# A change to a kernel

A Trainium2 kernel in raw Bass. Each change is traced through the code before it is run; then its result is given, and at the end why.

## The inputs

From the reference program:

~~~python
kernel_name = 'mk_decoder_postln_d2_seqx_r4_0d7c41'
~~~

The reference program's inputs, by name, type and shape:

~~~text
x: float32 [4, 512, 256]
ctx_1024: float32 [4, 1601, 256]
mask_BxS2_bk0: bool [4, 1601]
L0_attn_Wqkv: float32 [256, 768]
L0_attn_bqkv: float32 [768]
L0_attn_Wout: float32 [256, 256]
L0_attn_bout: float32 [256]
L0_attn_omega: float32 [2, 16, 16, 32]
L0_attn_quad_nodes: float32 [2]
L0_attn_quad_weights: float32 [2]
L0_xattn_W: float32 [256, 512]
L0_xattn_b: float32 [256]
L0_ffn_Wr: float32 [256, 8]
L0_ffn_br: float32 [8]
L0_ffn_ln_g: float32 [256]
L0_ffn_ln_b: float32 [256]
L0_ffn_W1: float32 [8, 256, 1024]
L0_ffn_b1: float32 [8, 1024]
L0_ffn_W2: float32 [8, 1024, 256]
L0_ffn_b2: float32 [8, 256]
L1_attn_in_proj_weight: float32 [3072, 256]
L1_attn_in_proj_bias: float32 [3072]
L1_attn_out_proj_weight: float32 [256, 1024]
L1_attn_out_proj_bias: float32 [256]
L1_xattn_kv_gate: float32 []
L1_xattn_gamma_media: float32 [256]
L1_xattn_beta_media: float32 [256]
L1_xattn_gamma_lat: float32 [256]
L1_xattn_beta_lat: float32 [256]
L1_xattn_Wq: float32 [256, 512]
L1_xattn_Wk: float32 [256, 512]
L1_xattn_Wv: float32 [256, 512]
L1_xattn_Wout: float32 [512, 256]
L1_ffn_gate_w: float32 [256, 8]
L1_ffn_w1: float32 [8, 256, 1024]
L1_ffn_b1: float32 [8, 1024]
L1_ffn_w2: float32 [8, 1024, 256]
L1_ffn_b2: float32 [8, 256]
~~~

## The kernel

This version passes the check below. Parts that the changes do not touch are left out, as marked.

~~~python
from contextlib import ExitStack
import numpy as np
import concourse.bass as bass
from concourse import mybir
F32 = mybir.dt.float32
F32R = mybir.dt.float32r
I32 = mybir.dt.int32
U32 = mybir.dt.uint32
U8 = mybir.dt.uint8
ALU = mybir.AluOpType
ACT = mybir.ActivationFunctionType
AX_X = mybir.AxisListType.X
P = 128
B, S, D = 4, 512, 256
KD = D // P
J = S // P
T = B * J
LN_EPS = 1e-5
E, F = 8, 1024
# ... lines 20 to 25 left out
def layer0_attention(nc, sc, g):
    ctx = ExitStack()
    numbers = g["a_sems"] = []
    with ctx:
        def sb(name, shape, dt=F32):
            return ctx.enter_context(nc.sbuf_tensor("a_" + name, shape, dt))
        def sem(name):
            s = ctx.enter_context(nc.semaphore("a_" + name))
            numbers.append(s.num)
            return s
# ... lines 36 to 77 left out
        mv = sb("mv", [P, 4, 2])
        ve = sb("ve", [P, 4])
        rs = sb("rs", [P, 4])
# ... lines 81 to 110 left out
        def uses(g_, place):
            b, s = g_ // J + 1, g_ % J
            made = []
# ... lines 114 to 197 left out
        def _(pool):
            n = [0]
            def link(ins):
                n[0] += 1
                ins.then_inc(pchain, 1)
                pool.wait_ge(pchain, n[0])
# ... lines 204 to 208 left out
            nc.gpsimd.tensor_scalar(fscale[:, 3:4], nodes[:, 0:1], 0.0, 2.0, ALU.max, ALU.mult).then_inc(consts, 1)
            nc.gpsimd.tensor_scalar(fscale[:, 1:2], nodes[:, 0:1], -1.0, None, ALU.mult).then_inc(consts, 1)
            nc.gpsimd.tensor_scalar(fscale[:, 2:3], nodes[:, 1:2], 0.0, 1.0 / M0, ALU.max, ALU.mult).then_inc(consts, 1)
            pool.wait_ge(consts, 5)
            nc.gpsimd.tensor_tensor(fscale[:, 0:1], fscale[:, 3:4], g["half"][:], ALU.pow).then_inc(consts, 1)
            def square(t):
# ... lines 215 to 217 left out
                nc.gpsimd.tensor_tensor(sq[:, t % 2, :], qk[:, t % J, :], qk[:, t % J, :], ALU.mult).then_inc(squared, 1)
            def scale(t):
# ... lines 220 to 223 left out
            def residual_input(b):
# ... lines 225 to 227 left out
                nc.gpsimd.tensor_tensor(x, x, bout[:, None, :].to_broadcast([P, J, D]), ALU.add).then_inc(xres_ready, 1)
            def rstd(i, t, mv_ready, ready):
                at = 2 * i + t % 2
                pool.wait_ge(mv_ready, t + 1)
                link(nc.gpsimd.tensor_scalar(ve[:, at:at + 1], mv[:, at, 1:2], LN_EPS, None, ALU.add))
                nc.gpsimd.tensor_tensor(rs[:, at:at + 1], ve[:, at:at + 1], g["mhalf"][:], ALU.pow).then_inc(ready, 1)
# ... lines 234 to 258 left out
        def _(act):
# ... lines 260 to 292 left out
            def turned(dst):
                turns[0] += 1
                act.wait_ge(turn_done, turns[0])
                nc.scalar.copy(dst[:], PS[:, TURN, 0:D].rearrange("p (k n) -> p k n", k=KD)).then_inc(turn_moved, 1)
# ... lines 297 to 315 left out
        def _(dve):
            n = [0]
            wides, outs = [0], [0]
            def token(ins):
                n[0] += 1
                ins.then_inc(chain, 1)
                return n[0]
            def link(ins):
                dve.wait_ge(chain, token(ins))
            def mean(b, k):
# ... lines 326 to 329 left out
                nc.vector.reduce_sum(csum[:, k:k + 1], ctxT[:], AX_X).then_inc(mean_ready, 1)
# ... lines 331 to 359 left out
            def clip(use):
# ... lines 361 to 370 left out
                nc.vector.tensor_scalar(dst, dst, fscale[:, 2:3], None, ALU.mult).then_inc(q_ready, 1)
# ... lines 372 to 405 left out
            def statistics(i, t, r, ready):
                at = 2 * i + t % 2
                link(nc.vector.bn_stats(bn[:, at, :], r))
                nc.vector.bn_aggr(mv[:, at, :], bn[:, at, :]).then_inc(ready, 1)
            def first_residual(t):
# ... lines 411 to 416 left out
                nc.vector.tensor_tensor(r, PS[:, OUT, 0:D], X[:, t, :], ALU.add).then_inc(out_read, 1)
                dve.wait_ge(out_read, outs[0])
                statistics(0, t, r, mv1_ready)
            def second_residual(t):
# ... lines 421 to 426 left out
                nc.vector.tensor_tensor(r, PS[:, OUT, 0:D], x1pb[:, t % 2, :], ALU.add).then_inc(out_read, 1)
                dve.wait_ge(out_read, outs[0])
                statistics(1, t, r, mv2_ready)
            def first_norm(t):
# ... lines 431 to 435 left out
                nc.vector.tensor_scalar(x1[:, t % 2, :], r1[:, t % 2, :], mv[:, at, 0:1], rs[:, at:at + 1],
                                        ALU.subtract, ALU.mult).then_inc(x1_ready, 1)
            def second_norm(t):
                dve.wait_ge(rs2_ready, t + 1)
                at = 2 + t % 2
                nc.vector.tensor_scalar(X[:, t, :], r2[:, t % 2, :], mv[:, at, 0:1], rs[:, at:at + 1],
                                        ALU.subtract, ALU.mult).then_inc(x2_ready, 1)
            def logits(t):
                outs[0] += 1
                dve.wait_ge(out_done, outs[0])
                nc.vector.tensor_tensor(LG[:, t, :], PS[:, OUT, 0:E], brt[:], ALU.add).then_inc(out_read, 1)
            def context(b):
                outs[0] += 1
                dve.wait_ge(out_done, outs[0])
                nc.vector.tensor_tensor(pb[:, b % 2, :], PS[:, OUT, 0:D], bx[:], ALU.add).then_inc(out_read, 1)
# ... lines 451 to 497 left out
        def _(pe):
            turns, wides, outs = [0], [0], [0]
            def fill(use):
# ... lines 501 to 515 left out
                elif kind == "f":
# ... lines 517 to 520 left out
                    half, at = p // 4, slice(64 * (p % 4 // 2), 64 * (p % 4 // 2) + 64)
# ... lines 522 to 531 left out
            def scores(t, k):
                b, first, pair = t // J, t % J // 2 * 2, 4 * (t % 2)
# ... lines 534 to 551 left out
            def weigh(t):
                b, first, pair = t // J, t % J // 2 * 2, 4 * (t % 2)
                later = first > 0
                if t >= 1:
                    pe.wait_ge(av_moved, t)
                if later:
                    pe.wait_ge(wide_read, WIDE_USE["S", b] + 1)
                pe.wait_ge(zeroed, 3)
                pe.wait_ge(masked, 2 * ROUNDS * (t + 1))
                for h in range(2):
                    def out(i, c):
                        return PS[32 * i:32 * i + HW0, AV, 2 * P * h + c:2 * P * (h + 1)]
                    for i in range(4):
                        nc.tensor.matmul(out(i, 0), v1[:, b % 2, first, 2 * (pair + i) + h, :], even[:, h, i, :],
                                         start=True, stop=False)
                    if later:
                        for i in range(4):
                            nc.tensor.matmul(out(i, 0), state[:, pair + i, h, :],
                                             qfT[:, b % 2, pair + i, first * P:(first + 2) * P], start=False, stop=False)
                    for i in range(4):
                        mm = nc.tensor.matmul(out(i, P), v1[:, b % 2, first + 1, 2 * (pair + i) + h, :], odd[:, h, i, :],
                                              start=False, stop=True)
                mm.then_inc(av_done, 1)
# ... lines 575 to 667 left out
        def sb(name, shape, dt=F32):
            return ctx.enter_context(nc.sbuf_tensor("f%d_%s" % (layer, name), shape, dt))
        def sem(name):
            return ctx.enter_context(nc.semaphore("f%d_%s" % (layer, name)))
# ... lines 672 to 688 left out
def dispatch(nc, g, layer, slot, tile_expert, gates, load_expert, b1, b2, b_loaded):
# ... lines 690 to 695 left out
    with ctx:
        def sb(name, shape, dt=F32):
            return ctx.enter_context(nc.sbuf_tensor("d%d_%s" % (layer, name), shape, dt))
        def sem(name):
            return ctx.enter_context(nc.semaphore("d%d_%s" % (layer, name)))
        before = sb("before", [P, P])
# ... lines 702 to 720 left out
        at = sb("at", [P, TC, E])
# ... lines 722 to 727 left out
        stats_ready, rs_ready, xn_done, xn_ready = sem("stats_ready"), sem("rs_ready"), sem("xn_done"), sem("xn_ready")
        if layer == 0:
# ... lines 730 to 733 left out
            mv = sb("mv", [P, T, 2])
            rs = sb("rs", [P, T])
# ... lines 736 to 747 left out
        def _(pool):
# ... lines 749 to 759 left out
            if layer == 0:
                pool.wait_ge(stats_ready, T)
                nc.gpsimd.tensor_scalar(rs[:], mv[:, :, 1], LN_EPS, None, ALU.add).then_inc(rs_ready, 1)
                pool.wait_ge(rs_ready, 1)
                nc.gpsimd.tensor_tensor(rs[:], rs[:], g["mhalf"][:].to_broadcast([P, T]), ALU.pow).then_inc(rs_ready, 1)
# ... lines 765 to 775 left out
        def _(act):
            act.wait_ge(ex_in, 1)
            if C == 1:
                nc.scalar.activation(ex[:], ex[:], ACT.Exp).then_inc(ex_done, 1)
            else:
                nc.scalar.activation(gd[:], gd[:], ACT.Exp).then_inc(ex_done, 1)
        @block.vector
        def _(dve):
            n = [0]
            def link(ins):
                n[0] += 1
                ins.then_inc(chain, 1)
                dve.wait_ge(chain, n[0])
            dve.wait_ge(consts, 6)
            link(nc.vector.tensor_scalar(less[:], iotaf[:, 0:E], -100.0, None, ALU.add))
            for c in range(C):
                src = LG if c == 0 else lg2
                link(nc.vector.reduce_max(top[:, c, :], src[:], AX_X))
                link(nc.vector.tensor_tensor(eq[:], src[:], top[:, c, :, None].to_broadcast([P, T, E]), ALU.is_equal))
                link(nc.vector.tensor_scalar(cand[:], eq[:], -100.0, None, ALU.mult))
                link(nc.vector.tensor_tensor(cand[:], cand[:], iotaf[:, None, 0:E].to_broadcast([P, T, E]), ALU.add))
                link(nc.vector.tensor_reduce(low[:], cand[:], AX_X, ALU.min))
                ins = nc.vector.tensor_tensor(oh[:, :, c, :], less[:, None, :].to_broadcast([P, T, E]),
                                              low[:, :, None].to_broadcast([P, T, E]), ALU.is_equal)
                if c < C - 1:
                    link(ins)
                    link(nc.vector.tensor_scalar(lg2[:], oh[:, :, c, :], -1e30, None, ALU.mult))
                    link(nc.vector.tensor_tensor(lg2[:], lg2[:], LG[:], ALU.add))
                else:
                    ins.then_inc(oh_ready, 1)
            if C == 1:
                nc.vector.tensor_tensor(ex[:], LG[:], top[:, 0, :, None].to_broadcast([P, T, E]),
# ... lines 808 to 810 left out
            if layer == 0:
                for t in range(T):
                    nc.vector.bn_stats(bn[:, t, :], X[:, t, :]).then_inc(bchain, 1)
                for t in range(T):
                    dve.wait_ge(bchain, t + 1)
                    nc.vector.bn_aggr(mv[:, t, :], bn[:, t, :]).then_inc(stats_ready, 1)
            dve.wait_ge(ex_done, 1)
            if C == 1:
                link(nc.vector.reduce_sum(gd[:], ex[:], AX_X))
                link(nc.vector.reciprocal(gates[:, :, 0], gd[:]))
            else:
                link(nc.vector.tensor_scalar(low[:], gd[:], 1.0, None, ALU.add))
                link(nc.vector.reciprocal(gates[:, :, 0], low[:]))
                link(nc.vector.tensor_tensor(gates[:, :, 1], gates[:, :, 0], gd[:], ALU.mult))
# ... lines 825 to 828 left out
            link(nc.vector.tensor_tensor_scan(flat(cum), flat(again), flat(tot), 0.0, ALU.mult, ALU.add))
            link(nc.vector.tensor_scalar(slotf[:, 0:T], iotaf[:, 0:T], float(P), None, ALU.mult))
            link(nc.vector.tensor_tensor(more[:], cum[:, :, TC - 1:TC].to_broadcast([P, E, T]),
                                         slotf[:, None, 0:T].to_broadcast([P, E, T]), ALU.is_gt))
            link(nc.vector.reduce_sum(ntile[:], more[:], AX_X))
            link(nc.vector.tensor_tensor_scan(tend[:], ones[:, 0:E], ntile[:], 0.0, ALU.mult, ALU.add))
            link(nc.vector.tensor_tensor(row0[:], tend[:], ntile[:], ALU.subtract))
            link(nc.vector.tensor_scalar(row0[:], row0[:], float(P), None, ALU.mult))
            link(nc.vector.tensor_tensor(base[:], cum[:], tot[:], ALU.subtract))
            link(nc.vector.tensor_tensor(base[:], base[:], row0[:, :, None].to_broadcast([P, E, TC]), ALU.add))
            link(nc.vector.tensor_tensor(at[:], PS[:, 0, 0:TC * E].rearrange("p (n e) -> p n e", e=E),
                                         base[:].rearrange("p e n -> p n e"), ALU.add))
            link(nc.vector.tensor_tensor(at[:], at[:], oh[:].rearrange("p t c e -> p (t c) e"), ALU.mult))
            link(nc.vector.reduce_sum(slotf[:], at[:], AX_X))
            nc.vector.tensor_copy(slot[:], slotf[:]).then_inc(slot_ready, 1)
            if layer == 0:
                dve.wait_ge(rs_ready, 2)
                dve.wait_ge(ln_loaded, 32)
                for t in range(T):
                    link(nc.vector.tensor_scalar(xn[:, t, :], X[:, t, :], mv[:, t, 0:1], rs[:, t:t + 1],
                                                 ALU.subtract, ALU.mult))
                    link(nc.vector.tensor_tensor(xn[:, t, :], xn[:, t, :], lng[:], ALU.mult))
                    nc.vector.tensor_tensor(xn[:, t, :], xn[:, t, :], lnb[:], ALU.add).then_inc(xn_ready, 1)
            link(nc.vector.tensor_tensor(past[:], iotaf[:, :, None].to_broadcast([P, NT + 2, E]),
                                         tend[:, None, :].to_broadcast([P, NT + 2, E]), ALU.is_ge))
            link(nc.vector.reduce_sum(tef[:], past[:], AX_X))
# ... lines 855 to 863 left out
def multiply(nc, g, layer, w1, w2, b1, b2, tile_expert, load_expert, w_loaded, b_loaded):
# ... lines 865 to 871 left out
    with ctx:
        def sb(name, shape, dt=F32):
            return ctx.enter_context(nc.sbuf_tensor("m%d_%s" % (layer, name), shape, dt))
        def sem(name):
            return ctx.enter_context(nc.semaphore("m%d_%s" % (layer, name)))
        own = sb("own", [P, KD * F])
# ... lines 878 to 883 left out
        own_ready = sem("own_ready")
# ... lines 885 to 916 left out
        def _(pe):
# ... lines 918 to 924 left out
            def hidden(i):
                pe.wait_ge(own_ready, i + 1)
# ... lines 927 to 929 left out
                for c in range(KF):
                    for k in range(KD):
                        mm = nc.tensor.matmul(PS[:, HB + 2 * (i % 2) + c // 4, (c % 4) * P:(c % 4 + 1) * P],
                                              own[:, k * F + c * P:k * F + (c + 1) * P], xT[:, i % 2, k, :],
# ... lines 934 to 957 left out
        def activate(eng, i, e):
# ... lines 959 to 961 left out
            for c in range(KF):
                src = PS[:, HB + 2 * (i % 2) + c // 4, (c % 4) * P:(c % 4 + 1) * P]
                bias = b1[:, bass.ds(e * KF + c, 1)]
                if layer == 0:
                    ins = nc.vector.tensor_scalar(hT[:, i % 2, c, :], src, bias, 0.0, ALU.add, ALU.max)
# ... lines 967 to 970 left out
        def _(act):
            def turned(i):
                act.wait_ge(xT_done, i + 1)
                if i >= 2:
                    act.wait_ge(h_done, i - 1)
                nc.scalar.copy(xT[:, i % 2], PS[:, XB + i % 2, 0:D].rearrange("p (k n) -> p k n", k=KD)).then_inc(xT_ready, 1)
            act.wait_ge(b_loaded, 32)
            turned(0)
            turned(1)
            for i in range(NT):
                if i + 2 < NT:
                    turned(i + 2)
# ... lines 983 to 985 left out
        def _(dve):
            def fetch(i):
# ... lines 988 to 992 left out
                nc.vector.tensor_copy(own[:], w1[:, bass.ds(e * (KD * F), KD * F)]).then_inc(own_ready, 1)
            dve.wait_ge(b_loaded, 32)
            fetch(0)
            for i in range(NT + 1):
# ... lines 997 to 1000 left out
                if i >= 1:
# ... lines 1002 to 1005 left out
                    nc.vector.tensor_tensor(y[:, (i - 1) % 2, :], PS[:, YB + (i - 1) % 2, 0:D], b2[:, bass.ds(e * D, D)], ALU.add)\
                        .then_inc(y_ready, 1)
def collect(nc, g, layer, slot, gates, room):
# ... lines 1009 to 1013 left out
    with ctx:
        def sb(name, shape, dt=F32):
            return ctx.enter_context(nc.sbuf_tensor("c%d_%s" % (layer, name), shape, dt))
        def sem(name):
            return ctx.enter_context(nc.semaphore("c%d_%s" % (layer, name)))
        yg = room[:, 0:T * C * D].rearrange("p (t c d) -> p t c d", t=T, c=C)
        bn, mv, ve, rs = sb("bn", [P, T, 6]), sb("mv", [P, T, 2]), sb("ve", [P, T]), sb("rs", [P, T])
        gathered = [sem("gathered%d" % i) for i in range(T // GROUP)]
        chain, stats_ready, rs_ready = sem("chain"), sem("stats_ready"), sem("rs_ready")
# ... lines 1023 to 1026 left out
        def _(sp):
            if layer == 1:
                for q in range(T // GROUP):
                    sp.wait_ge(x_ready, q + 1)
                    at = slice(q * GROUP, (q + 1) * GROUP)
# ... lines 1032 to 1034 left out
        def _(pool):
            for q in range(T // GROUP + LAG):
# ... lines 1037 to 1041 left out
                if q >= LAG:
                    at = slice((q - LAG) * GROUP, (q - LAG + 1) * GROUP)
                    pool.wait_ge(stats_ready, q - LAG + 1)
                    nc.gpsimd.tensor_scalar(ve[:, at], mv[:, at, 1], LN_EPS, None, ALU.add).then_inc(ve_ready, 1)
                    pool.wait_ge(ve_ready, q - LAG + 1)
                    nc.gpsimd.tensor_tensor(rs[:, at], ve[:, at], g["mhalf"][:].to_broadcast([P, GROUP]), ALU.pow)\
                        .then_inc(rs_ready, 1)
        @block.vector
        def _(dve):
            n = [0]
            def link(ins):
                n[0] += 1
                ins.then_inc(chain, 1)
                dve.wait_ge(chain, n[0])
            for q in range(T // GROUP + LAG):
                if q < T // GROUP:
                    dve.wait_ge(gathered[q], 16 * GROUP * C)
                    tiles = range(q * GROUP, (q + 1) * GROUP)
                    for c in range(C):
                        for t in tiles:
                            ins = nc.vector.scalar_tensor_tensor(X[:, t, :], yg[:, t, c, :], gates[:, t, c:c + 1],
                                                                 X[:, t, :], ALU.mult, ALU.add)
# ... lines 1064 to 1067 left out
                    for t in tiles:
                        ins = nc.vector.bn_aggr(mv[:, t, :], bn[:, t, :])
                    ins.then_inc(stats_ready, 1)
                if q >= LAG:
                    dve.wait_ge(rs_ready, q - LAG + 1)
                    for t in range((q - LAG) * GROUP, (q - LAG + 1) * GROUP):
                        ins = nc.vector.tensor_scalar(X[:, t, :], X[:, t, :], mv[:, t, 0:1], rs[:, t:t + 1],
                                                      ALU.subtract, ALU.mult)
# ... lines 1076 to 1078 left out
H1, HD1 = 16, 64
P1 = H1 * HD1
NB1 = 3 * P1 + D
BF16 = mybir.dt.bfloat16
def layer1_weights(nc, ctx, g):
    w = g["l1_w"] = ctx.enter_context(nc.sbuf_tensor("l1_w", [P, KD, 3 * P1], F32))
# ... lines 1085 to 1089 left out
    def prepare(pool, chain):
        whole = w[0:1].rearrange("p k n -> p (k n)")[:, 0:NB1]
        first = w[0:1].rearrange("p k n -> p (k n)")[:, NB1:NB1 + NB1 // 2].bitcast(BF16)
        n = [0]
        def link(ins):
            n[0] += 1
            ins.then_inc(chain, 1)
            pool.wait_ge(chain, n[0])
        pool.dma_start(whole, g["L1_attn_b"][0:1, :]).then_inc(b_loaded, 16)
        pool.wait_ge(g["consts"], g["n_consts"])
        link(nc.gpsimd.tensor_copy(ones3[:], g["ones"][0:3, :]))
        pool.wait_ge(b_loaded, 16)
        for i in range(3):
            if i >= 1:
                pool.wait_ge(sent, 16 * i)
            link(nc.gpsimd.tensor_copy(first, whole))
            pool.dma_start(bias[i:i + 1, :], first).then_inc(sent, 16)
            if i < 2:
                link(nc.gpsimd.tensor_tensor(whole, whole, first, ALU.subtract))
        pool.wait_ge(sent, 48)
        for k in range(KD):
            for part in range(3):
                at = slice(part * P1, (part + 1) * P1)
                pool.dma_start(w[:, k, at], g["L1_attn_w"][:, k, at]).then_inc(loaded, 16)
        g["l1_loads"] = 3 * KD
    g["l1_prepare"] = prepare
def layer1_attention(nc, top, g):
    ctx = ExitStack()
    with ctx:
        def sb(name, shape, dt=F32):
            return ctx.enter_context(nc.sbuf_tensor("l1_" + name, shape, dt))
        def sem(name):
            return ctx.enter_context(nc.semaphore("l1_" + name))
        PS, X, ident = g["PS"], g["X"], g["ident"]
        w, w_loaded = g["l1_w"], g["l1_loaded"]
        wo = sb("wo", [P, KF, D])
        wo_loaded = sem("wo_loaded")
        RING, PB, OB = 4, 4, 6
        bias, ones3, bias_sent = g["l1_bias"], g["l1_ones3"], g["l1_bias_sent"]
# ... lines 1129 to 1137 stand in the diff
        r = sb("r", [P, B, D])
        bn, mv, ve, rs = sb("bn", [P, B, 6]), sb("mv", [P, B, 2]), sb("ve", [P, B]), sb("rs", [P, B])
# ... lines 1140 to 1146 stand in the diff
        TURNED = B // 2
        CHUNKS = [(s, n) for s in range(B) for n in range(4)] + [(s, n) for s in range(B) for n in (4, 5)]
        USES = TURNED + len(CHUNKS)
        QK = TURNED + 4 * B
        PAIRS = sorted(((s, t) for s in range(B) for t in range(B)), key=max)
        POOL_PAIRS = (2, 5, 8, 11, 14)
        NP = len(POOL_PAIRS)
        def tile(s, grp):
            return X[:, s * J + grp, :]
        def heads(grp, s, part):
# ... lines 1157 to 1169 stand in the diff
            g["clear"](sp, 1)
        @block.gpsimd
        def _(pool):
            for grp in range(J):
# ... lines 1174 to 1188 stand in the diff
            def move(grp, u):
                n = grp * USES + u
                act.wait_ge(ring_done, n + 1)
                if u < TURNED:
                    dst = xT[:, 2 * u:2 * u + 2].rearrange("p s k n -> p (s k n)")
                else:
                    s, m = CHUNKS[u - TURNED]
                    dst = qkv[:, grp % 2, s, m * 512:(m + 1) * 512]
                    if grp >= 2 and u == TURNED:
                        act.wait_ge(o_ready, (grp - 1) * B)
# ... lines 1199 to 1215 stand in the diff
                n = grp * B + s
                act.wait_ge(oT_done, n + 1)
                if n >= 2:
                    act.wait_ge(proj_done, n - 1)
                nc.scalar.copy(oT[:, s % 2].rearrange("p c n -> p (c n)"),
# ... lines 1221 to 1241 stand in the diff
            def token(ins):
                n[0] += 1
                ins.then_inc(chain, 1)
                return n[0]
# ... lines 1246 to 1261 stand in the diff
                s, t = PAIRS[i]
# ... lines 1263 to 1317 stand in the diff
            def fill(grp, u):
                n = grp * USES + u
                if n >= RING:
                    pe.wait_ge(ring_free, n - RING + 1)
                bank = PS[:, n % RING, :]
                if u < TURNED:
                    for i in range(2):
                        for k in range(KD):
                            mm = nc.tensor.transpose(bank[:, (i * KD + k) * P:(i * KD + k + 1) * P],
                                                     tile(2 * u + i, grp)[:, k * P:(k + 1) * P], ident[:])
                else:
                    s, m = CHUNKS[u - TURNED]
                    if u == TURNED:
                        pe.wait_ge(ring_free, grp * USES + TURNED)
                    at = slice(m * 512, (m + 1) * 512)
                    nc.tensor.matmul(bank, ones3[:], bias[:, at], start=True, stop=False)
                    for k in range(KD):
                        mm = nc.tensor.matmul(bank, xT[:, s, k, :], w[:, k, at], start=False, stop=(k == KD - 1))
                mm.then_inc(ring_done, 1)
            def turn_out(grp, s):
                n = grp * B + s
                pe.wait_ge(o_ready, n + 1)
                if n >= 1:
                    pe.wait_ge(oT_ready, n)
                for c in range(KF):
                    mm = nc.tensor.transpose(PS[:, OB + c // 4, (c % 4) * P:(c % 4 + 1) * P],
                                             o[:, s, c * P:(c + 1) * P], ident[:])
                mm.then_inc(oT_done, 1)
            def project(grp, s):
# ... lines 1347 to 1352 left out
                nc.tensor.matmul(out, ones3[:], bias[:, 3 * P1:NB1], start=True, stop=False)
                for c in range(KF):
                    mm = nc.tensor.matmul(out, oT[:, s % 2, c, :], wo[:, c, :], start=False, stop=(c == KF - 1))
                mm.then_inc(proj_done, 1)
            pe.wait_ge(w_loaded, 16 * g["l1_loads"])
            pe.wait_ge(bias_sent, 48)
            for u in range(USES):
                fill(0, u)
            for grp in range(J):
                if grp + 1 < J:
                    for u in range(USES):
# ... lines 1364 to 1372 left out
def layer1_cross(nc, top, g):
# ... lines 1374 to 1386 left out
    NPC = len(PIECES)
# ... lines 1388 to 1392 left out
    with ctx:
        def sb(name, shape, dt=F32):
            return ctx.enter_context(nc.sbuf_tensor("x_" + name, shape, dt))
        def sem(name):
            return ctx.enter_context(nc.semaphore("x_" + name))
# ... lines 1398 to 1406 left out
        NS = CT + J
        bn, mv, ve, rs = sb("bn", [P, NS, 6]), sb("mv", [P, NS, 2]), sb("ve", [P, NS]), sb("rs", [P, NS])
# ... lines 1409 to 1426 left out
        stats_ready, eps_added, rs_ready, ln_ready = sem("stats_ready"), sem("eps_added"), sem("rs_ready"), sem("ln_ready")
# ... lines 1428 to 1432 left out
        summed, av_done, o_ready = sem("summed"), sem("av_done"), sem("o_ready")
# ... lines 1434 to 1444 left out
        def uses(s, gi):
            made = []
            if s == -1:
                if gi == 0:
                    for i in range(len(CGROUPS)):
                        made += turns(0, i)
                    made += [("q", 0, 0)] + [("K", 0, 0, c) for c in range(NG)]
                return made
            b, i = s // UB, s % UB
            p = i // 2
            if exists(s):
                if i % 2 == 0:
                    made += [("K", b, p, NG - 1)] if gi == 0 and s > 0 else []
                    made.append(("V", b, p, gi))
                else:
                    nb, np_ = (b, p + 1) if p + 1 < PAIRS_X else (b + 1, 0)
                    if nb < B:
                        made.append(("K", nb, np_, gi - 1) if gi >= 1 else ("q", nb, np_))
                at = (i - TURN_SLOT) * NG + gi
                if b + 1 < B and 0 <= at < KD * len(CGROUPS):
                    made.append(("N", b + 1) + divmod(at, KD))
            if b >= 1:
                if i == 2 and gi in (2, 4):
                    made.append(("O", b - 1, gi // 2 - 1))
                if i in (4, 5) and gi in (1, 3):
                    made.append(("x" if gi == 1 else "L", b - 1, i - 4))
            return made
# ... lines 1472 to 1500 left out
        def key_cols(c):
            return slice(EDGES[c] * P, EDGES[c + 1] * P)
        def piece_of(t):
            return next(k for k, (lo, hi) in enumerate(PIECES) if lo <= t < hi)
        def scores_at(u, t):
            k = piece_of(t)
            first = 2 * ((u * NPC + k) % 2)
            at = t - PIECES[k][0]
            return first, slice(at * QN, (at + 1) * QN)
# ... lines 1510 to 1533 left out
        def _(pool):
            def rstd(b):
                pool.wait_ge(stats_ready, b + 1)
                nc.gpsimd.tensor_scalar(ve[:], mv[:, :, 1], LN_EPS, None, ALU.add).then_inc(eps_added, 1)
                pool.wait_ge(eps_added, b + 1)
                nc.gpsimd.tensor_tensor(rs[:], ve[:], g["mhalf"][:].to_broadcast([P, NS]), ALU.pow).then_inc(rs_ready, 1)
            def rstd_out(b):
                pool.wait_ge(mv2_ready, J * (b + 1))
                nc.gpsimd.tensor_scalar(ve2[:], mv2[:, :, 1], LN_EPS, None, ALU.add).then_inc(eps2_added, 1)
                pool.wait_ge(eps2_added, b + 1)
                nc.gpsimd.tensor_tensor(rs2[:], ve2[:], g["mhalf"][:].to_broadcast([P, J]), ALU.pow).then_inc(rs2_ready, 1)
            nc.gpsimd.memset(mv[:, CT - 1, :], 1.0).then_inc(consts, 1)
            nc.gpsimd.memset(kvT[:, :, :, KEYS:KT * P], 0.0).then_inc(consts, 1)
            def add_up(u, k):
# ... lines 1548 to 1551 left out
                if k < 7:
                    first = tile[:, 0:2, :] if k == 0 else total2[:]
                    ins = nc.gpsimd.tensor_tensor(total2[:], first, tile[:, 2 * k + 2:2 * k + 4, :], ALU.add)
                elif k == 7:
                    if u >= 1:
                        pool.wait_ge(av_done, u * NG)
                    ins = nc.gpsimd.tensor_tensor(total[:], total2[:, 0, :], total2[:, 1, :], ALU.add)
                else:
                    ins = nc.gpsimd.tensor_tensor(total[:], total[:], tile[:, KT - 1, :], ALU.add)
                ins.then_inc(summed, 1)
            rstd(0)
            for s in SLOTS:
                b, i = s // UB, s % UB
                for gi in range(NG):
                    if s >= 0 and i == 3 and gi == 0 and b + 1 < B:
                        rstd(b + 1)
                    if s >= 0 and i == 3 and gi == 0 and b >= 1:
                        rstd_out(b - 1)
                    for u, ks_ in ((s - 2, {0: (4, 5), 1: (6, 7, 8)}), (s - 1, {1: (0,), 2: (1, 2), 3: (3,)})):
                        if exists(u) and u < UNITS - 1:
                            for k in ks_.get(gi, ()):
                                add_up(u, k)
        @block.scalar
        def _(act):
            def move(use):
                act.wait_ge(ring_done, USE[use] + 1)
                src = bank(use)
                if use[0] == "N":
# ... lines 1580 to 1586 left out
                    ins = nc.scalar.activation(dst, src[:, 0:wd], ACT.Identity, bias=cols[:, at + KD + k:at + KD + k + 1],
                                               scale=cols[:, at + k:at + k + 1])
# ... lines 1589 to 1597 left out
                else:
                    _, b, half = use
                    if (b, half) > (0, 0):
                        act.wait_ge(ring_done, USE[("L", b - 1, 1) if half == 0 else ("L", b, 0)] + 1)
                    ins = nc.scalar.copy(x5T[:].rearrange("p j k n -> p (j k n)"), src)
                ins.then_inc(moved, 1)
            def exponent(u, c):
                act.wait_ge(lowered, u * NPC + LOWERED[c])
                p_ = pt[:, u % 2, EDGES[c]:EDGES[c + 1], :]
                nc.scalar.activation(p_, p_, ACT.Exp).then_inc(exp_done, 1)
            act.wait_ge(w_loaded, 16 * 6)
            act.wait_ge(mask_ready, 1)
            for s in SLOTS:
                for gi in range(NG):
# ... lines 1612 to 1618 left out
                    if exists(s):
                        b = s // UB
                        for t in TILES[gi]:
# ... lines 1622 to 1625 left out
                            first, half = scores_at(s, t)
                            nc.scalar.activation(pt[:, s % 2, t, :].rearrange("p (h n) -> p h n", h=2),
                                                 PS[:, first:first + 2, half], ACT.Identity,
# ... lines 1629 to 1632 left out
        def _(dve):
            n = [0]
            def token(ins):
                n[0] += 1
                ins.then_inc(chain, 1)
                return n[0]
            def link(ins):
                dve.wait_ge(chain, token(ins))
            def stats(b, i):
# ... lines 1642 to 1644 left out
                return token(nc.vector.bn_stats(bn[0:np_, i, :], src))
            def aggregate(b, i, after):
                _, _, np_ = source(b, i)
                dve.wait_ge(chain, after)
                ins = nc.vector.bn_aggr(mv[0:np_, i, :], bn[0:np_, i, :])
                if i == NS - 1:
                    ins.then_inc(stats_ready, 1)
            def normalise(b, i):
                src, dst, np_ = source(b, i)
                if i == 0:
                    dve.wait_ge(rs_ready, b + 1)
                nc.vector.tensor_scalar(dst, src, mv[0:np_, i, 0:1], rs[0:np_, i:i + 1], ALU.subtract, ALU.mult)\
                    .then_inc(ln_ready, 1)
            def gate(b):
                dve.wait_ge(moved, MOVED[last_turn(b)])
                for k in range(KD):
                    ins = nc.vector.tensor_scalar(kvT[:, b % 2, k, S2:KEYS], latT[:, k, :], cols[:, 4 * KD:4 * KD + 1], None, ALU.mult)
                ins.then_inc(gated, 1)
            def taken(use):
                src = bank(use)
                dve.wait_ge(ring_done, USE[use] + 1)
                if use[0] == "O":
                    _, b, half = use
                    for i in range(2):
                        j = 2 * half + i
                        x = X[:, b * J + j, :]
                        ins = nc.vector.tensor_tensor(x, src[:, i * D:(i + 1) * D], x, ALU.add)
                        if i == 0:
                            first = token(ins)
                    ins.then_inc(read, 1)
                    for i in range(2):
                        j = 2 * half + i
                        if i == 0:
                            dve.wait_ge(chain, first)
# ... lines 1679 to 1682 left out
                else:
                    first = use[1] * J + 2 * use[2]
                    nc.vector.tensor_copy(LG[:, first:first + 2, :], src[:, 0:2 * E].rearrange("p (j e) -> p j e", e=E))\
# ... lines 1686 to 1702 left out
            def high(u):
                dve.wait_ge(t_done, u + 1)
                nc.vector.reduce_max(nm[:, u % 2, :], PS[:, MB, :].rearrange("p (j n) -> p j n", n=P), AX_X).then_inc(nm_ready, 1)
# ... lines 1706 to 1712 left out
            def weighted(u):
# ... lines 1714 to 1718 left out
                nc.vector.tensor_tensor(o[:, p, hq * QN:(hq + 1) * QN], PS[:, AVB, 0:QN], rb[:], ALU.mult).then_inc(o_ready, 1)
            dve.wait_ge(mask_loaded, 16)
            nc.vector.tensor_scalar(maskf[:], mask8[:], -1e30, None, ALU.mult).then_inc(mask_ready, 1)
# ... lines 1722 to 1770 left out
        def _(pe):
            def fill(use):
# ... lines 1773 to 1807 left out
                elif kind == "O":
                    _, b, half = use
                    pe.wait_ge(o_ready, (b + 1) * UB)
# ... lines 1811 to 1815 left out
                elif kind == "x":
                    _, b, half = use
                    pe.wait_ge(x5_ready, b * J + 2 * half + 2)
# ... lines 1819 to 1831 left out
            for s in SLOTS:
                for gi in range(NG):
                    def weigh(u):
                        b, p, hq = unit(u)
                        pe.wait_ge(exp_done, u * NG + gi + 1)
                        if gi == 0 and u >= 1:
                            pe.wait_ge(o_ready, u)
                        released(pe, ("V", b, p, gi))
                        for t in TILES[gi]:
                            for h in range(2):
                                mm = nc.tensor.matmul(PS[h * HDX:(h + 1) * HDX, AVB, 0:QN],
                                                      vs[:, p % 2, t, h * HDX:(h + 1) * HDX],
                                                      pt[:, u % 2, t, h * QN:(h + 1) * QN],
                                                      start=(t == 0), stop=False)
                        if u == UNITS - 1:
                            for t in TILES[gi]:
                                for h in range(2):
                                    mm = nc.tensor.matmul(PS[h * HDX:(h + 1) * HDX, AVB, QN:2 * QN], ones[:, 0:HDX],
                                                          pt[:, u % 2, t, h * QN:(h + 1) * QN], start=False, stop=(t == KT - 1))
                        elif gi == NG - 1:
                            pe.wait_ge(summed, (u + 1) * SUMS)
                            for h in range(2):
                                mm = nc.tensor.matmul(PS[h * HDX:(h + 1) * HDX, AVB, QN:2 * QN], ones[:, 0:HDX],
                                                      total[:, h * QN:(h + 1) * QN], start=False, stop=True)
                        mm.then_inc(av_done, 1)
                    def scores():
# ... lines 1858 to 1860 left out
                        for t in TILES[gi]:
# ... lines 1862 to 1865 left out
                            first, half = scores_at(s, t)
# ... lines 1867 to 1872 left out
                    def turned(u):
                        pe.wait_ge(s_most, u * KT + KT)
                        if u >= 1:
                            pe.wait_ge(lowered, u * NPC)
                        for j in range(SPAN // P):
                            mm = nc.tensor.transpose(PS[:, MB, j * P:(j + 1) * P], most[:, j * P:(j + 1) * P], ident[:])
                        mm.then_inc(t_done, 1)
# ... lines 1880 to 1933 left out
def constants(nc, ctx, g):
    sb = lambda name, shape, dt=F32: ctx.enter_context(nc.sbuf_tensor(name, shape, dt))
# ... lines 1936 to 1940 left out
    g["half"] = sb("half", [P, 1])
    g["mhalf"] = sb("mhalf", [P, 1])
# ... lines 1943 to 1947 left out
    def clear(eng, layer):
        n = tiles_of(layer + 1) + 2
        eng.wait_ge(g["consts"], g["n_consts"])
        eng.dma_start(g["xs%d" % layer].rearrange("(n p) d -> p n d", p=P),
                      zeros[:, None, :].to_broadcast([P, n, D])).then_inc(g["xs_cleared"], 16)
# ... lines 1953 to 1957 left out
    with nc.Block() as block:
        @block.gpsimd
        def _(pool):
            pool.memset(g["ident"][:], 0.0).then_inc(g["consts"], 1)
            pool.memset(g["ones"][:], 1.0).then_inc(g["consts"], 1)
            pool.memset(g["half"][:], 0.5).then_inc(g["consts"], 1)
            pool.memset(g["mhalf"][:], -0.5).then_inc(g["consts"], 1)
# ... lines 1965 to 2028 left out
~~~

## The check

Each version is built for the chip and then run in the instruction-level simulator with its race detector on. The run must end, and the outputs must be finite and agree with the reference within bounds. A version can fail by a data race, a semaphore race, a deadlock, NaN or inf, wrong values, a read of memory that it has not written, or a refusal by the build. The simulator fills memory that was never written with NaN and refuses most reads of bytes that still belong to an earlier tile. The race detector takes semaphore waits and drains, with what follows from them, as order. Queue order serves between TensorE's matmuls and transposes, except in the row-tile case below; on another engine it does not order a compute instruction's write after an earlier compute instruction's read, whatever the distance. It also counts as data races, when nothing orders them, two engines on one PSUM bank and 32-partition quadrant, reads included; two matmuls from different row tiles of one tiling mode into one bank and quadrant; and two Pool instructions in which different Q7 cores both read or both write the same 16 partitions, the cores being counted from each operand's start partition. A wait on an engine's compute instruction covers its earlier compute instructions. Most reads of SBUF or PSUM bytes last written under another tensor's name are refused, padding included.

## Change 1, to the kernel above

~~~diff
--- before.py
+++ after.py
@@ -1129,9 +1129,9 @@
         xT = sb("xT", [P, B, KD, P])
         qkv = sb("qkv", [P, 2, B, 3 * P1])
         prod = sb("prod", [P, 2, P1])
-        pp = sb("pp", [P, 1, P1])
+        pp = sb("pp", [P, P1])
         wp = sb("wp", [P, 2, P1])
-        sc = sb("sc", [P, B, B, H1])
+        sc = sb("sc", [P, 2, B, B, H1])
         mx = sb("mx", [P, B, H1])
         o = sb("o", [P, B, P1])
         oT = sb("oT", [P, 2, KF, P])
@@ -1140,7 +1140,7 @@
         chain = sem("chain")
         ring_done, ring_free = sem("ring_done"), sem("ring_free")
         pp_ready, pp_used, sc_ready, ex_ready, attn_ready = sem("pp_ready"), sem("pp_used"), sem("sc_ready"), sem("ex_ready"), sem("attn_ready")
-        wp_ready, third_added, o_ready = sem("wp_ready"), sem("third_added"), sem("o_ready")
+        own_ready, wp_ready, third_added, o_ready = sem("own_ready"), sem("wp_ready"), sem("third_added"), sem("o_ready")
         oT_done, oT_ready, proj_done = sem("oT_done"), sem("oT_ready"), sem("proj_done")
         r_ready, mv_ready, rs_ready, x_ready = sem("r_ready"), sem("mv_ready"), sem("rs_ready"), sem("x_ready")
         block = ctx.enter_context(nc.Block())
@@ -1157,13 +1157,15 @@
             return qkv[:, grp % 2, s, part * P1:(part + 1) * P1].rearrange("p (h d) -> p h d", d=HD1)
         def by_head(a):
             return a.rearrange("p (h d) -> p h d", d=HD1)
-        def share(s, t):
-            return sc[:, s, t, :, None].to_broadcast([P, H1, HD1])
+        def share(grp, s, t):
+            return sc[:, grp % 2, s, t, :, None].to_broadcast([P, H1, HD1])
         def rstd(pool, grp):
-            pool.wait_ge(mv_ready, (grp + 1) * B)
-            nc.gpsimd.tensor_scalar(ve[:], mv[:, :, 1], LN_EPS, None, ALU.add).then_inc(rs_ready, 1)
-            pool.wait_ge(rs_ready, 2 * grp + 1)
-            nc.gpsimd.tensor_tensor(rs[:], ve[:], g["mhalf"][:].to_broadcast([P, B]), ALU.pow).then_inc(rs_ready, 1)
+            for half in range(2):
+                n, at = 2 * grp + half, slice(2 * half, 2 * half + 2)
+                pool.wait_ge(mv_ready, 2 * n + 2)
+                nc.gpsimd.tensor_scalar(ve[:, at], mv[:, at, 1], LN_EPS, None, ALU.add).then_inc(rs_ready, 1)
+                pool.wait_ge(rs_ready, 2 * n + 1)
+                nc.gpsimd.tensor_tensor(rs[:, at], ve[:, at], g["mhalf"][:].to_broadcast([P, 2]), ALU.pow).then_inc(rs_ready, 1)
         @block.sync
         def _(sp):
             sp.dma_start(wo[:], g["L1_attn_wo"]).then_inc(wo_loaded, 16)
@@ -1174,15 +1176,12 @@
                 for k, i in enumerate(POOL_PAIRS):
                     s, t = PAIRS[i]
                     pool.wait_ge(ring_free, grp * USES + TURNED + 4 * (max(s, t) + 1))
-                    if k == 0:
-                        if grp >= 1:
-                            pool.wait_ge(pp_used, grp * NP)
-                    else:
+                    if grp * NP + k >= 1:
                         pool.wait_ge(pp_used, grp * NP + k)
-                    nc.gpsimd.tensor_tensor(by_head(pp[:, 0, :]), heads(grp, s, 0), heads(grp, t, 1), ALU.mult)\
-                        .then_inc(pp_ready, 1)
-                if grp >= 1:
-                    rstd(pool, grp - 1)
+                    nc.gpsimd.tensor_tensor(by_head(pp[:]), heads(grp, s, 0), heads(grp, t, 1), ALU.mult).then_inc(pp_ready, 1)
+                    if k == 0 and grp >= 2:
+                        rstd(pool, grp - 2)
+            rstd(pool, J - 2)
             rstd(pool, J - 1)
         @block.scalar
         def _(act):
@@ -1199,17 +1198,15 @@
                 nc.scalar.copy(dst, PS[:, n % RING, :]).then_inc(ring_free, 1)
             def weigh(grp, part):
                 s, t, q = part // 8, 2 + part // 4 % 2, part % 4
-                if q == 0:
-                    if part == 0:
-                        act.wait_ge(attn_ready, grp + 1)
-                        if grp >= 1:
-                            act.wait_ge(o_ready, grp * B)
-                    if s >= 1:
-                        act.wait_ge(third_added if t == 2 else o_ready, grp * B + s)
+                if part == 0:
+                    act.wait_ge(attn_ready, grp + 1)
+                    act.wait_ge(ring_free, (grp + 1) * USES)
+                if q == 0 and grp + s >= 1:
+                    act.wait_ge(third_added if t == 2 else o_ready, grp * B + s)
                 for h in range(4 * q, 4 * q + 4):
                     ins = nc.scalar.activation(wp[:, t % 2, h * HD1:(h + 1) * HD1],
                                                qkv[:, grp % 2, t, 2 * P1 + h * HD1:2 * P1 + (h + 1) * HD1],
-                                               ACT.Copy, scale=sc[:, s, t, h:h + 1])
+                                               ACT.Copy, scale=sc[:, grp % 2, s, t, h:h + 1])
                 if q == 3:
                     ins.then_inc(wp_ready, 1)
             def turned(grp, s):
@@ -1221,21 +1218,32 @@
                                PS[:, OB:OB + 2, :].rearrange("p b n -> p (b n)")).then_inc(oT_ready, 1)
             for u in range(USES):
                 move(0, u)
-            EXP_AT = (3, 9, 9, 3)
+            def weigh_to(grp, made, end):
+                for part in range(made, end):
+                    weigh(grp, part)
+                return max(made, end)
             for grp in range(J):
                 made = 0
-                for u in range(USES):
-                    if grp + 1 < J:
+                if grp >= 1:
+                    turned(grp - 1, 0)
+                    act.wait_ge(sc_ready, grp + 1)
+                    nc.scalar.activation(sc[:, grp % 2], sc[:, grp % 2], ACT.Exp, scale=HD1 ** -0.5).then_inc(ex_ready, 1)
+                    for s in range(1, B):
+                        turned(grp - 1, s)
+                        made = weigh_to(grp, made, 4 * s)
+                if grp + 1 < J:
+                    for u in range(USES):
                         move(grp + 1, u)
-                    if u == EXP_AT[grp]:
-                        act.wait_ge(sc_ready, grp + 1)
-                        nc.scalar.activation(sc[:], sc[:], ACT.Exp, scale=HD1 ** -0.5).then_inc(ex_ready, 1)
-                    if u > EXP_AT[grp]:
-                        while made < 32 and made < 32 * (u - EXP_AT[grp]) / (USES - 1 - EXP_AT[grp]):
-                            weigh(grp, made)
-                            made += 1
-                for s in range(B):
-                    turned(grp, s)
+                        if grp == 0 and u == 2:
+                            act.wait_ge(sc_ready, 1)
+                            nc.scalar.activation(sc[:, 0], sc[:, 0], ACT.Exp, scale=HD1 ** -0.5).then_inc(ex_ready, 1)
+                        if grp >= 1 or u >= 3:
+                            made = weigh_to(grp, made, min(made + 2, 16 if u < 6 else 24 if u < 10 else 32))
+            for s in range(B):
+                while made < min(32, 8 * s + 16):
+                    weigh(J - 1, made)
+                    made += 1
+                turned(J - 1, s)
         @block.vector
         def _(dve):
             n = [0]
@@ -1246,16 +1254,15 @@
             def link(ins):
                 dve.wait_ge(chain, token(ins))
             def residual(grp, s):
-                if s == 0:
-                    dve.wait_ge(proj_done, (grp + 1) * B)
+                dve.wait_ge(proj_done, grp * B + s // 2 * 2 + 2)
                 nc.vector.tensor_tensor(r[:, s, :], PS[:, PB + s // 2, (s % 2) * D:(s % 2 + 1) * D], tile(s, grp), ALU.add)\
                     .then_inc(r_ready, 1)
                 dve.wait_ge(r_ready, grp * B + s + 1)
                 link(nc.vector.bn_stats(bn[:, s, :], r[:, s, :]))
                 nc.vector.bn_aggr(mv[:, s, :], bn[:, s, :]).then_inc(mv_ready, 1)
-            def norm(grp):
-                dve.wait_ge(rs_ready, 2 * grp + 2)
-                for s in range(B):
+            def norm(grp, half):
+                dve.wait_ge(rs_ready, 4 * grp + 2 * half + 2)
+                for s in (2 * half, 2 * half + 1):
                     nc.vector.tensor_scalar(tile(s, grp), r[:, s, :], mv[:, s, 0:1], rs[:, s:s + 1],
                                             ALU.subtract, ALU.mult).then_inc(x_ready, 1)
             def score(grp, i, product):
@@ -1263,55 +1270,75 @@
                 if i in POOL_PAIRS:
                     k = POOL_PAIRS.index(i)
                     dve.wait_ge(pp_ready, grp * NP + k + 1)
-                    nc.vector.reduce_sum(sc[:, s, t, :], by_head(pp[:, 0, :]), AX_X).then_inc(pp_used, 1)
+                    nc.vector.reduce_sum(sc[:, grp % 2, s, t, :], by_head(pp[:]), AX_X).then_inc(pp_used, 1)
                 else:
                     dve.wait_ge(chain, product)
-                    token(nc.vector.reduce_sum(sc[:, s, t, :], by_head(prod[:, own(i) % 2, :]), AX_X))
+                    token(nc.vector.reduce_sum(sc[:, grp % 2, s, t, :], by_head(prod[:, own(i) % 2, :]), AX_X))
             def own(i):
                 return i - sum(p < i for p in POOL_PAIRS)
+            def first_two(grp, s):
+                if grp >= 1:
+                    dve.wait_ge(oT_done, (grp - 1) * B + s + 1)
+                link(nc.vector.tensor_tensor(by_head(o[:, s, :]), heads(grp, 0, 2), share(grp, s, 0), ALU.mult))
+                link(nc.vector.tensor_tensor(by_head(prod[:, s % 2, :]), heads(grp, 1, 2), share(grp, s, 1), ALU.mult))
+                nc.vector.tensor_tensor(o[:, s, :], o[:, s, :], prod[:, s % 2, :], ALU.add).then_inc(own_ready, 1)
+            def add(grp, s, t):
+                m = grp * B + s
+                dve.wait_ge(wp_ready, 2 * m + t - 1)
+                dve.wait_ge(own_ready if t == 2 else third_added, m + 1)
+                nc.vector.tensor_tensor(o[:, s, :], o[:, s, :], wp[:, t % 2, :], ALU.add)\
+                    .then_inc(third_added if t == 2 else o_ready, 1)
             for grp in range(J):
                 product = {}
                 for i in range(B * B + 1):
+                    for m in {0: (0, 1), 1: (2,), 2: (3,), 3: (4,), 4: (5,), 6: (6,), 8: (7,)}.get(i, ()) if grp >= 1 else ():
+                        add(grp - 1, m // 2, 2 + m % 2)
                     if i < B * B and i not in POOL_PAIRS:
                         if own(i) >= 2:
                             dve.wait_ge(chain, n[0])
                         s, t = PAIRS[i]
                         dve.wait_ge(ring_free, grp * USES + TURNED + 4 * (max(s, t) + 1))
+                        if grp >= 1 and own(i) < 2:
+                            dve.wait_ge(own_ready, grp * B)
                         product[i] = token(nc.vector.tensor_tensor(
                             by_head(prod[:, own(i) % 2, :]), heads(grp, s, 0), heads(grp, t, 1), ALU.mult))
                     if i >= 1:
                         score(grp, i - 1, product.get(i - 1))
-                    if grp >= 1 and i in (4, 5, 6, 7):
-                        residual(grp - 1, i - 4)
-                if grp >= 1:
-                    norm(grp - 1)
+                    if grp >= 2 and i in (5, 9):
+                        norm(grp - 2, i // 8)
                 dve.wait_ge(chain, n[0])
                 dve.wait_ge(pp_used, (grp + 1) * NP)
-                link(nc.vector.reduce_max(mx[:], sc[:].rearrange("p s t h -> p s h t"), AX_X))
-                nc.vector.tensor_tensor(sc[:], sc[:], mx[:, :, None, :].to_broadcast([P, B, B, H1]),
+                now = sc[:, grp % 2]
+                link(nc.vector.reduce_max(mx[:], now.rearrange("p s t h -> p s h t"), AX_X))
+                nc.vector.tensor_tensor(now, now, mx[:, :, None, :].to_broadcast([P, B, B, H1]),
                                         ALU.subtract).then_inc(sc_ready, 1)
                 dve.wait_ge(ex_ready, grp + 1)
-                link(nc.vector.reduce_sum(mx[:], sc[:].rearrange("p s t h -> p s h t"), AX_X))
+                link(nc.vector.reduce_sum(mx[:], now.rearrange("p s t h -> p s h t"), AX_X))
                 link(nc.vector.reciprocal(mx[:], mx[:]))
-                nc.vector.tensor_tensor(sc[:], sc[:], mx[:, :, None, :].to_broadcast([P, B, B, H1]), ALU.mult)\
+                nc.vector.tensor_tensor(now, now, mx[:, :, None, :].to_broadcast([P, B, B, H1]), ALU.mult)\
                     .then_inc(attn_ready, 1)
                 dve.wait_ge(attn_ready, grp + 1)
                 dve.wait_ge(ring_free, (grp + 1) * USES)
                 for s in range(B):
-                    at = grp * 2 * B + 2 * s
-                    if grp >= 1:
-                        dve.wait_ge(oT_done, (grp - 1) * B + s + 1)
-                    first = token(nc.vector.tensor_tensor(by_head(o[:, s, :]), heads(grp, 0, 2), share(s, 0), ALU.mult))
-                    link(nc.vector.tensor_tensor(by_head(prod[:, 0, :]), heads(grp, 1, 2), share(s, 1), ALU.mult))
-                    link(nc.vector.tensor_tensor(o[:, s, :], o[:, s, :], prod[:, 0, :], ALU.add))
-                    dve.wait_ge(wp_ready, at + 1)
-                    nc.vector.tensor_tensor(o[:, s, :], o[:, s, :], wp[:, 0, :], ALU.add).then_inc(third_added, 1)
-                    dve.wait_ge(third_added, grp * B + s + 1)
-                    dve.wait_ge(wp_ready, at + 2)
-                    nc.vector.tensor_tensor(o[:, s, :], o[:, s, :], wp[:, 1, :], ALU.add).then_inc(o_ready, 1)
-            for s in range(B):
-                residual(J - 1, s)
-            norm(J - 1)
+                    first_two(grp, s)
+                    if grp == J - 1 and s >= 2:
+                        add(grp, s - 2, 2)
+                        add(grp, s - 2, 3)
+                if grp >= 1:
+                    for s in range(B):
+                        residual(grp - 1, s)
+            last = J - 1
+            add(last, 2, 2)
+            add(last, 2, 3)
+            norm(last - 1, 0)
+            norm(last - 1, 1)
+            add(last, 3, 2)
+            add(last, 3, 3)
+            for half in range(2):
+                for s in (2 * half, 2 * half + 1):
+                    residual(last, s)
+            for half in range(2):
+                norm(last, half)
             dve.wait_ge(x_ready, J * B)
         @block.tensor
         def _(pe):
~~~

### Trace

Step 1. The diff, in order.
- Buffers: `pp` becomes `[P, P1]`, same bytes. `sc` becomes `[P, 2, B, B, H1]`, 1024 to 2048 bytes per partition.
- Semaphore `own_ready` is added.
- `share` takes `grp`. `rstd` runs as two halves over `ve`, `rs`, `mv`, with `rs_ready` reaching 4 per group.
- Pool: the `pp_used` wait is merged, and `rstd(grp - 2)` comes after pair k = 0.
- ACT: `weigh` has new waits. `turned(grp - 1, s)`, the exponent and 12 weigh parts come before the moves. The moves interleave parts under caps 16, 24, 32.
- DVE: `residual` and `norm` by halves. `first_two` and `add` are split, with the adds of group grp-1 spread through the next score loop by a table. There is a new tail.

Step 2. Constants. B = 4, J = 4, TURNED = 2, CHUNKS has 16 + 8 = 24 entries, so USES = 26. In one group u = 0, 1 are transposes, u = 2..5 are s = 0, u = 6..9 are s = 1, u = 10..13 are s = 2. PAIRS sorted by max starts (0,0), (0,1), (1,0), (1,1), (0,2). Pool takes indices 2, 5, 8, 11, 14. Each `move(grp, u)` adds one to `ring_free`, so after it the count is 26·grp + u + 1.

Step 3. Are the shapes legal? `sc[:, grp % 2, s, t, :, None]` gives `[P, 16, 1]`, broadcast to `[P, 16, 64]`. `now.rearrange("p s t h -> p s h t")` has four dims as before. `mv[:, at, 1]` is `[P, 2]`, matching `ve[:, at]`. `sc` is written by the `reduce_sum` calls over all 16 pairs before `reduce_max` reads it. Space grows by 1 KiB and the total cannot be formed.

Step 4. Is `prod` safe in `first_two`? s = 2 writes `prod[:, 0, :]`, which the s = 0 final add reads without a following wait on `own_ready`. Between them the s = 1 `link` calls wait on later DVE instructions, which covers the s = 0 add. In the next loop `dve.wait_ge(own_ready, grp * B)` covers both slots. Ordered.

Step 5. Is `o` safe? `add(…, 2)` waits `own_ready` m + 1, `add(…, 3)` waits `third_added` m + 1, and `first_two` in the next group waits `oT_done`. Each access to `o[:, s]` has its wait.

Step 6. `wp` slots: `weigh` with q = 0 waits `third_added if t == 2 else o_ready` at grp·B + s, so slot 1 is free for (grp, s) only after `add` number grp·B + s with t = 3 has completed. The data is protected; the schedule of these waits against DVE's waits must be run by hand.

Step 7. Trip grp = 0 on ACT. Exponent at u = 2. Parts reach 2 at u = 3, 8 at u = 6, 16 at u = 10, 18 at u = 11. Part 8 (u = 7) needs `third_added` 1: DVE, in group 1 at i = 0, makes `add(0,0,2)` once `wp_ready` is 1. Part 12 (u = 9) needs `o_ready` 1, also at i = 0. Part 16 (u = 11) needs `add(0,1,2)` at i = 1; the i = 0 product needs `ring_free` 26 + 2 + 4 = 32, met at u = 5. Part 20 (u = 13) needs `add(0,1,3)` at i = 2; the i = 1 product needs 36, met at u = 9. Part 28 (u = 17) needs `add(0,2,3)` at i = 4, behind the same 36. This group goes through.

Step 8. Start of grp = 1 on ACT. `turned(0, 0)` needs `oT_done` 1; `o_ready` 1 exists. PE's exact order in lines 1364 to 1372 is left out; the fills of group 1 stand ahead as printed. The exponent waits `sc_ready` 2, which DVE reaches after its adds of group 0. `turned(0, 1)`, parts 0..3, `turned(0, 2)`, parts 4..7, `turned(0, 3)`, then part 8, which needs `third_added` 5. DVE gets there after `first_two(1, 0..3)` (needs `oT_done` 4) and `residual(0, 0..3)` (needs `proj_done` 4); ACT has already issued all four `turned`. In group 2, i = 0 it makes `add(1,0,2)` and `add(1,0,3)` with `wp_ready` 9 and 10. So made = 12.

Step 9. Moves of group 2 inside ACT's grp = 1, by `min(made + 2, 16 if u < 6 else 24 if u < 10 else 32)`:
- u = 0: 14; u = 1: 16; u = 2..5: stays 16.
- u = 6: 18, parts 16, 17. Part 16 is s = 2, t = 2 and needs `third_added` 6, that is `add(1,1,2)`, at DVE i = 1. The i = 0 product needs `ring_free` 52 + 2 + 4 = 58, met after u = 5. Fine.
- u = 7: 20, parts 18, 19.
- u = 8: 22, parts 20, 21. Part 20: s = 20 // 8 = 2, t = 2 + 5 % 2 = 3, q = 0. It waits `o_ready` 1·4 + 2 = 6.

Step 10. Who gives `o_ready` 6? Only `add(1, 1, 3)`, m = 3 in the table, placed by `2: (3,)` at i = 2. Must DVE first pass something that ACT has still to do? At i = 1 it runs `add(1,1,2)` and then, since 1 is not in POOL_PAIRS, `dve.wait_ge(ring_free, grp * USES + TURNED + 4 * (max(s, t) + 1))` with pair (0, 1): 52 + 2 + 8 = 62. After `move(2, 8)` the count is 52 + 9 = 61. The 62nd increment belongs to `move(2, 9)`, which stands on ACT's queue after parts 20 and 21.

Step 11. Can anything else close the gap? The `ring_free` increment is in `move` alone, and ACT's queue is strict FIFO in the Trainium skill (PSUM page), so `move(2, 9)` cannot overtake. DVE waits in order too, so `add(1,1,3)` cannot precede the product's wait. `o_ready` at that moment is 5 (four from group 0, one from `add(1,0,3)`). ACT waits for 6, DVE for 62: a cycle on every schedule. The first group escaped because its parts start at u = 3 with made = 0; here they start with 12.

Step 12. Remaining places, briefly. `rstd(0)` on Pool in group 2 follows pair k = 0, which waits `ring_free` 62 as well, so it hangs with them. `rs_ready` waits 2n + 1 match the increments, one add and one pow per half. `residual` waits `proj_done` 2 and 4 per bank pair, matching `PB + s // 2`. `mv` is rewritten by `residual(1)` only after `norm(0)` has waited for `rs_ready`. No race is found ahead of the stall.

Step 13. Weighing. The cycle in steps 9 to 11 rests on printed lines only and does not depend on timing. The hidden PE lines could stall earlier, with the same kind of result. The forecast is a deadlock in ACT's group 1 at u = 8: part 20 on `o_ready` 6 against DVE's product (0, 1) on `ring_free` 62.

Verdict before the run: it deadlocks (chance of passing: 3 in 100).

### Result

The version deadlocked.

~~~text
DeadlockException: Deadlock detected!
simulate(): machine quiescent with 52 timeline(s) still parked — deadlock:
  core 0 I-10256: parked on SemWait { wait: SyncWait { sync_type: semaphore, id: 190, ant_name: Some("l1_ring_free"), wait_mode: sem_ge_imm, wait_value: Some(62), wait_reg: None }, receive_overhead_ns: 11 }
  core 0 I-10966: parked on SemWait { wait: SyncWait { sync_type: semaphore, id: 190, ant_name: Some("l1_ring_free"), wait_mode: sem_ge_imm, wait_value: Some(62), wait_reg: None }, receive_overhead_ns: 29 }
  core 0 I-11388: parked on SemWait { wait: SyncWait { sync_type: semaphore, id: 97, ant_name: Some("barrier_Pool_Activation_PE_DVE_SP_release"), wait_mode: sem_ge_imm, wait_value: Some(1), wait_reg: None }, receive_overhead_ns: 0 }
[cut]
~~~

## Trying a fix

Steps 9 to 11 found it: `l1_ring_free` 62 in the message is DVE's product (0, 1), while ACT's part 20 needs `o_ready` 6 before `move(2, 9)`. Part 20 must follow that move, so the cap must be 20 below u = 9.

~~~diff
--- before.py
+++ after.py
@@ -1239,5 +1239,5 @@
                             nc.scalar.activation(sc[:, 0], sc[:, 0], ACT.Exp, scale=HD1 ** -0.5).then_inc(ex_ready, 1)
                         if grp >= 1 or u >= 3:
-                            made = weigh_to(grp, made, min(made + 2, 16 if u < 6 else 24 if u < 10 else 32))
+                            made = weigh_to(grp, made, min(made + 2, 16 if u < 6 else 20 if u < 9 else 32))
             for s in range(B):
                 while made < min(32, 8 * s + 16):
~~~

Parts 20 and 21 now follow `move(grp + 1, 9)`, which gives the awaited count 62, or 88 in the next group. Parts 24 and 28 need adds at i = 3 and 4, behind that same count. Group 0 keeps its order, and no buffer or semaphore count changes. The remaining risk is a race or stall in the later groups or tail, which the deadlock hid, likely around the left-out PE lines. Recounting the printed waits finds none. Chance of passing: 85 in 100.

The patched version passed the check.

The pass confirms that the later groups and the tail run without a race or stall in the simulator (not run on a chip). The patch cures the cycle. In groups 1 and 2 all 32 parts are now made at u = 14 instead of 13. "Part 20 must follow that move" is too strong: the table's `2: (3,)` could be mended instead, with `add` m = 3 placed ahead of the i = 1 product.

## Why change 1 failed

A wait is sound only if its increment can come without anything that stands behind that wait on the same queue. The rule comes from the code's waits, the Trainium skill's in-order ScalarE and VectorE queues (PSUM page), and its hang guide, which names unsatisfiable semaphore waits. A chip would hang too (not run). Before the change, both `wp` adds stood in their own group, ahead of the next group's score loop.

The trace in hindsight. The forecast was right. Steps 9 to 11 decided it, by carrying `made` from 12 through the caps to part 20 at u = 8. Step 8 leaned on PE's order, which is left out; the two parked waits on 62 show that the run got that far. Step 12 also foresaw a Pool wait on 62. The patched version bears out step 7's pattern for the later groups and shows no race behind the stall.

To carry over. When work that one engine hands back is deferred into another engine's next loop, run the semaphore counts for each group's own starting offset: a first group that starts with nothing made can pass while a middle group, started with 12 parts made, closes a cycle.
